# A change to a kernel

A Trainium2 kernel in raw Bass. Each change is traced through the code before it is run; then its result is given, and at the end why.

## The inputs

From the reference program:

~~~python
kernel_name = 'mk_flamingo_gated_d1_seqx_r4_c8a348'
~~~

The reference program's inputs, by name, type and shape:

~~~text
x: float32 [4, 512, 256]
ctx_1024: float32 [4, 512, 256]
g_xattn: float32 [1]
g_ffn: float32 [1]
L0_xattn_wq: float32 [1024, 256]
L0_xattn_wk: float32 [1024, 256]
L0_xattn_wv: float32 [1024, 256]
L0_xattn_wo: float32 [256, 1024]
L0_ffn_shared_up: float32 [2, 128, 256]
L0_ffn_shared_down: float32 [2, 256, 128]
L0_ffn_routed_up: float32 [16, 128, 256]
L0_ffn_routed_down: float32 [16, 256, 128]
L0_ffn_router_w: float32 [16, 256]
~~~

## The kernel

This version passes the check below. Parts that the changes do not touch are left out, as marked.

~~~python
from contextlib import ExitStack
import numpy as np
from concourse import mybir
F32 = mybir.dt.float32
F32R = mybir.dt.float32r
ALU = mybir.AluOpType
ACT = mybir.ActivationFunctionType
AX_X = mybir.AxisListType.X
P = 128
B, L, D = 4, 512, 256
H, DH, W = 16, 64, 64
HALF = DH // 2
ROPE_BASE = 10000.0
KC = D // P
TT = L // P
G = 4
GD = G * DH
GROUPS = H // G
UNITS = B * GROUPS
CHUNKS = UNITS * G
NS, NR, TOPK = 2, 16, 4
# ... lines 22 to 25 left out
MASKED = -1e30
PIECE = KC * D
WPIECES = 4 * GROUPS
# ... lines 29 to 32 left out
def build(nc, x_d, ctx_d, gx_d, gf_d, w_d, e_d, rw_d, cos_d, sin_d, mask_d, ident_d, out_d):
    with ExitStack() as ctx:
        def sb(name, shape, dt=F32):
            return ctx.enter_context(nc.sbuf_tensor(name, shape, dt))
        def sem(name):
            return ctx.enter_context(nc.semaphore(name))
# ... lines 39 to 42 left out
        xTh = [sb(f"xTh{i}", [P, KC, L], F32R) for i in range(2)]
        xTl = [sb(f"xTl{i}", [P, KC, L], F32R) for i in range(2)]
        craw = sb("craw", [P, KC, L])
        cos = sb("cos", [P, L])
        sin = sb("sin", [P, 2, L])
        mask = sb("mask", [P, 2, P])
        ident = sb("ident", [P, P])
# ... lines 50 to 55 left out
        gates_in = sb("gates_in", [P, 2])
        tg = sb("tg", [P, 2])
        rw = sb("rw", [P, KC, NR])
        rwh = sb("rwh", [P, KC, NR], F32R)
        rwl = sb("rwl", [P, KC, NR], F32R)
        sizes = dict(rot1=(2, 2, L), rot2=(2, 2, L), qT=(2, 2, L), kT=(2, 2, W + L),
                     v_al=(2, TT, GD), v_sh=(2, TT, GD))
        arena = sb("arena", [P, sum(int(np.prod(s)) for s in sizes.values())])
        cuts, at = {}, 0
        for name, (a, b, c) in sizes.items():
            cuts[name] = arena[:, at:at + a * b * c].rearrange("p (a b c) -> p a b c", a=a, b=b)
            at += a * b * c
        rot1, rot2 = cuts["rot1"], cuts["rot2"]
        qT, kT = cuts["qT"], cuts["kT"]
        v_al, v_sh = cuts["v_al"], cuts["v_sh"]
# ... lines 71 to 81 stand in the diff
        act_f = prob[:, :, :, :].rearrange("p a t c -> p a (t c)")
        lmax = sb("lmax", [P, TT])
        lex = sb("lex", [P, TT, NR])
        lexp = sb("lexp", [P, TT, NR])
# ... lines 86 to 89 left out
        rep = sb("rep", [P, TT, NR + SENT])
        gate = sb("gate", [P, TT, NR])
        gT = craw[0:NR, 0, :]
        gT_d = nc.dram_tensor("gate_scratch", (B, NR, L), F32).ap()
# ... lines 94 to 103 stand in the diff
        w_lo_v = sem("w_lo_v")
        w_lo_p = sem("w_lo_p")
        rw_hi, rw_lo = sem("rw_hi"), sem("rw_lo")
        c_hi, c_lo = sem("c_hi"), sem("c_lo")
        tg_done = sem("tg_done")
        ln_stat = sem("ln_stat")
        ln_rstd = sem("ln_rstd")
        ln_norm = sem("ln_norm")
        xT_pe, xT_hi, xT_lo = sem("xT_pe"), sem("xT_hi"), sem("xT_lo")
        qk_pe, qk_mul, qk_add = sem("qk_pe"), sem("qk_mul"), sem("qk_add")
        q_in = [sem(f"q_in{i}") for i in range(2)]
        k_in = [sem(f"k_in{i}") for i in range(2)]
# ... lines 116 to 123 stand in the diff
        r_pe, r_sub, r_exp, r_gate = sem("r_pe"), sem("r_sub"), sem("r_exp"), sem("r_gate")
        gT_pe, gT_out, gT_dram = sem("gT_pe"), sem("gT_out"), sem("gT_dram")
        gate_in = [sem(f"gate_in{i}") for i in range(NR)]
        up_pe, f_gelu, f_mul = sem("up_pe"), sem("f_gelu"), sem("f_mul")
        f_hi, f_lo, down_pe = sem("f_hi"), sem("f_lo"), sem("down_pe")
        z_out, out_done = sem("z_out"), sem("out_done")
        def slot(i):
# ... lines 131 to 138 stand in the diff
            b, g = divmod(u, GROUPS)
# ... lines 140 to 162 stand in the diff
                first = NS + 4 * (u - (UNITS - 2))
                jobs += [("w", expert_piece(e)) for e in range(first, first + 4)]
            steps.append((c, jobs))
        experts = [(b, e) for b in range(B) for e in range(NE)]
        N = len(experts)
        after = {n: [] for n in range(N + 2)}
        after[0] += [("w", expert_piece(e)) for e in range(NE - 4, NE)]
        for b in range(B - 1):
            for e, kind in ((1, "stat"), (2, "norm"), (4, "xT"), (7, "r"), (10, "gT")):
# ... lines 172 to 178 stand in the diff
        def banks(job):
            if job in ring_at:
# ... lines 181 to 193 stand in the diff
        def side(j):
            return 0 if j < B else (j - B) % 2
        def wait_w_lo(eng, i):
            if i < 3:
                eng.wait_ge(w_lo_v, i + 1)
            else:
                eng.wait_ge(w_lo_p, i - 2)
        def wait_slot_free(eng, i):
# ... lines 202 to 208 stand in the diff
            def load_piece(i):
                if i >= RAW:
                    sp.wait_ge(w_hi, i - RAW + 1)
                    wait_w_lo(sp, i - RAW)
                src = w_d[i] if i < WPIECES else e_d[i - WPIECES]
                sp.dma_start(raw[:, i % RAW, :], src).then_inc(in_raw[i % RAW], 16)
            def load_ctx(b):
                if b:
                    sp.wait_ge(c_lo, b)
                sp.dma_start(craw[:, :, :], ctx_d[b]).then_inc(in_ctx, 16)
            def lay_heads(u, is_k):
                i = 2 * u + is_k
                sp.wait_ge(qk_add, i + 1)
                if u >= 2:
                    sp.wait_ge(s_pe, G * (u - 1))
                if is_k and u < 2:
                    sp.wait_ge(pool_init, 1)
                for h in range(G):
                    for half in range(2):
                        row = (h % 2) * DH + half * HALF
                        dst = (kT[row:row + HALF, u % 2, h // 2, W:W + L] if is_k
                               else qT[row:row + HALF, u % 2, h // 2, :])
                        sp.dma_start(dst, rot1[h * HALF:(h + 1) * HALF, i % 2, half, :]
                                     ).then_inc((k_in if is_k else q_in)[u % 2], 16)
            def shift_values(u):
                sp.wait_ge(v_out, u + 1)
                sp.dma_start(v_sh[W:P, u % 2, :, :], v_al[0:W, u % 2, :, :]).then_inc(v_in[u % 2], 16)
                sp.dma_start(v_sh[0:W, u % 2, 1:TT, :],
                             v_al[W:P, u % 2, 0:TT - 1, :]).then_inc(v_in[u % 2], 16)
            def spread_gates(b):
                sp.wait_ge(gT_out, b + 1)
                sp.dma_start(gT_d[b], gT).then_inc(gT_dram, 16)
                sp.wait_ge(gT_dram, 16 * (b + 1))
                for r in range(NR):
                    if b:
                        sp.wait_ge(f_mul, (b - 1) * NR + r + 1)
                    elif r == 0:
# ... lines 246 to 259 stand in the diff
                sp.dma_start(x[:, b, :, :], x_d[b]).then_inc(in_x[b], 16)
            def store(b):
                sp.wait_ge(z_out, b + 1)
                sp.dma_start(out_d[b], x[:, b, :, :]).then_inc(out_done, 16)
            def do(job):
                kind, n = job
                if kind == "w" and n + RAW < WPIECES + NE:
                    load_piece(n + RAW)
                elif kind == "ctx" and n + 1 < B:
                    load_ctx(n + 1)
                elif kind in "qk":
                    lay_heads(n, kind == "k")
                elif kind == "v":
                    shift_values(n)
                elif kind == "gT":
                    spread_gates(n)
                elif kind == "z":
                    store(n)
            for job in jobs_a + [j for n in range(N + 2) for j in after[n]]:
                do(job)
            sp.wait_ge(out_done, 16 * B)
        @block.gpsimd
        def _(pool):
# ... lines 283 to 287 left out
            pool.memset(kT[:, :, :, 0:W], 0.0)
            pool.memset(v_sh[0:W, :, 0, :], 0.0)
# ... lines 290 to 292 left out
            def do(job):
                kind, n = job
                if kind == "w" and n >= 3:
                    pool.wait_ge(w_hi, n + 1)
                    pool.tensor_tensor(wl[:, slot(n), :], raw[:, n % RAW, :],
                                       wh[:, slot(n), :].bitcast(F32),
                                       ALU.subtract).then_inc(w_lo_p, 1)
                elif kind == "ctx":
                    pool.wait_ge(c_hi, n + 1)
                    pool.tensor_tensor(xTl[1][:, :, :], craw[:, :, :], xTh[1][:, :, :].bitcast(F32),
                                       ALU.subtract).then_inc(c_lo, 1)
                elif kind in "qk":
                    i = 2 * n + (kind == "k")
                    pool.wait_ge(qk_mul, i + 1)
                    pool.tensor_tensor(rot1[:, i % 2, :, :], rot1[:, i % 2, :, :],
                                       rot2[:, i % 2, :, :], ALU.add).then_inc(qk_add, 1)
                elif kind == "stat":
                    pool.wait_ge(ln_stat, n + 1)
                    link(pool.tensor_scalar(vare[:, :], mv[:, :, 1], EPS, None, ALU.add))
                    pool.tensor_tensor(rstd[:, :], vare[:, :], mhalf[:, :],
                                       ALU.pow).then_inc(ln_rstd, 1)
            for job in jobs_a + [j for n in range(N + 2) for j in after[n]]:
# ... lines 315 to 323 stand in the diff
                if job in ring_at:
                    act.activation(dst[:, :, :], both_banks(job)[:, :, :], ACT.Copy).then_inc(done, 1)
                else:
                    act.activation(dst[:, 0, :], two[0], ACT.Copy)
                    act.activation(dst[:, 1, :], two[1], ACT.Copy).then_inc(done, 1)
            def do(job):
                kind, n = job
                if kind == "w":
                    act.wait_ge(in_raw[n % RAW], 16 * (n // RAW + 1))
                    wait_slot_free(act, n)
                    act.activation(wh[:, slot(n), :], raw[:, n % RAW, :], ACT.Copy).then_inc(w_hi, 1)
                elif kind == "ctx":
                    act.wait_ge(in_ctx, 16 * (n + 1))
                    if n:
                        act.wait_ge(v_pe, GROUPS * n)
                    act.activation(xTh[1][:, :, :], craw[:, :, :], ACT.Copy).then_inc(c_hi, 1)
                elif kind == "xT":
                    round_bank_pair(xTh[side(n)], job, xT_pe, xT_hi)
# ... lines 342 to 356 stand in the diff
            def softmax_numerator(c):
                act.wait_ge(s_max, c + 1)
                if c >= 2:
                    act.wait_ge(p_pe, c - 1)
                for t in range(TT):
                    last = act.activation(prob[:, c % 2, t, :], sneg[:, c % 2, t, :], ACT.Exp,
                                          bias=nmax[:, c % 4, t:t + 1], scale=-1.0,
                                          accum_out=rsum[:, c % 4, t:t + 1])
# ... lines 365 to 380 stand in the diff
                act.wait_ge(up_pe, n + 1)
                if n >= 2:
                    act.wait_ge(f_lo, n - 1)
                act.activation(act_g[:, n % 2, :], ring[(n // 2) % 2][:, n % 2, :],
                               ACT.Gelu).then_inc(f_gelu, 1)
            def round_gated(n):
# ... lines 387 to 391 left out
                if n < 2:
                    act.wait_ge(y_pe, UNITS)
                else:
                    act.wait_ge(down_pe, n - 1)
                src = act_g if e < NS else act_f
                act.activation(oTh[:, n % 2, :], src[:, n % 2, :], ACT.Copy).then_inc(f_hi, 1)
# ... lines 398 to 405 left out
        def _(dve):
# ... lines 407 to 411 left out
            def rest_bank_pair(dst, hi, job, hi_done, done):
                dve.wait_ge(hi_done, job[1] + 1)
                two = banks(job)
                if job in ring_at:
                    dve.tensor_tensor(dst[:, :, :], both_banks(job)[:, :, :], hi[:, :, :].bitcast(F32),
                                      ALU.subtract).then_inc(done, 1)
                else:
                    dve.tensor_tensor(dst[:, 0, :], two[0], hi[:, 0, :].bitcast(F32), ALU.subtract)
                    dve.tensor_tensor(dst[:, 1, :], two[1], hi[:, 1, :].bitcast(F32),
                                      ALU.subtract).then_inc(done, 1)
            def statistics(j):
# ... lines 423 to 425 left out
                else:
                    dve.wait_ge(y_out, GROUPS * (b + 1))
# ... lines 428 to 433 left out
            def normalise(j):
# ... lines 435 to 437 left out
                for t in range(TT):
                    last = dve.tensor_scalar(xn[:, t, :], x[:, j % B, t, :], mv[:, t, 0:1],
                                             rstd[:, t:t + 1], ALU.subtract, ALU.mult)
                last.then_inc(ln_norm, 1)
            def rotate(job):
                kind, u = job
# ... lines 444 to 450 stand in the diff
                both = both_banks(job)
                dve.tensor_tensor(rot1[:, i % 2, :, :], both[:, :, :],
                                  cos[:, :].unsqueeze(1).to_broadcast([P, 2, L]), ALU.mult)
                dve.tensor_tensor(rot2[:, i % 2, :, :], both[:, ::-1, :], sin[:, :, :],
                                  ALU.mult).then_inc(qk_mul, 1)
            def router(b):
                job = ("r", b)
                logits = banks(job)[0][:, 0:TT * NR].rearrange("p (t e) -> p t e", t=TT)
                dve.wait_ge(r_pe, b + 1)
                link(dve.tensor_reduce(lmax[:, :], logits, AX_X, ALU.max))
                dve.tensor_tensor(lex[:, :, :], logits,
                                  lmax[:, :].unsqueeze(2).to_broadcast([P, TT, NR]),
                                  ALU.subtract).then_inc(r_sub, 1)
                dve.wait_ge(r_exp, b + 1)
                link(dve.tensor_reduce(lsum[:, :], lexp[:, :, :], AX_X, ALU.add))
                link(dve.reciprocal(linv[:, :], lsum[:, :]))
                if b == 0:
                    dve.wait_ge(pool_init, 1)
                link(dve.tensor_tensor(pr[:, :, 0:NR], lexp[:, :, :],
                                       linv[:, :].unsqueeze(2).to_broadcast([P, TT, NR]), ALU.mult))
# ... lines 471 to 479 left out
                dve.scalar_tensor_tensor(gate[:, :, :], rep[:, :, 0:NR], -1.5, pr[:, :, 0:NR],
                                         ALU.is_lt, ALU.mult).then_inc(r_gate, 1)
            def do(job):
                kind, n = job
                if kind == "w" and n < 3:
                    dve.wait_ge(w_hi, n + 1)
                    dve.tensor_tensor(wl[:, slot(n), :], raw[:, n % RAW, :],
                                      wh[:, slot(n), :].bitcast(F32), ALU.subtract
                                      ).then_inc(w_lo_v, 1)
                elif kind == "stat":
                    statistics(n)
                elif kind == "norm":
                    normalise(n)
                elif kind == "xT":
# ... lines 494 to 501 stand in the diff
                    if n:
                        dve.wait_ge(y_out, n)
                    else:
                        dve.wait_ge(tg_done, 1)
                    dve.scalar_tensor_tensor(x[:, b, :, :].rearrange("p t d -> p (t d)"),
                                             both_banks(job)[:, :, :].rearrange("p a n -> p (a n)"),
                                             tg[:, 0:1], x[:, b, :, :].rearrange("p t d -> p (t d)"),
                                             ALU.mult, ALU.add).then_inc(y_out, 1)
                elif kind == "r":
                    router(n)
                elif kind == "gT":
                    dve.wait_ge(gT_pe, n + 1)
                    if n:
                        dve.wait_ge(gT_dram, 16 * n)
                    dve.tensor_copy(gT, banks(job)[0][0:NR, :]).then_inc(gT_out, 1)
                elif kind == "z":
                    dve.wait_ge(down_pe, NE * (n + 1))
                    for i in range(2):
                        last = dve.scalar_tensor_tensor(
                            x[:, n, 2 * i:2 * i + 2, :].rearrange("p t d -> p (t d)"),
                            psS[i][:, :, :].rearrange("p t c -> p (t c)"), tg[:, 1:2],
                            x[:, n, 2 * i:2 * i + 2, :].rearrange("p t d -> p (t d)"),
                            ALU.mult, ALU.add)
# ... lines 525 to 530 stand in the diff
                    last = dve.tensor_tensor_reduce(sneg[:, c % 2, t, :], psS[c % 2][:, t, :],
# ... lines 532 to 564 stand in the diff
                b, e = experts[n]
                r = e - NS
                dve.wait_ge(f_gelu, n + 1)
                dve.wait_ge(gate_in[r], 16 * (b + 1))
                dve.wait_ge(f_hi, n - 1)
                dve.tensor_tensor(act_f[:, n % 2, :], act_g[:, n % 2, :], gate_bc[:, r, :],
                                  ALU.mult).then_inc(f_mul, 1)
            def rest_gated(n):
                b, e = experts[n]
                dve.wait_ge(f_hi, n + 1)
                src = act_g if e < NS else act_f
                dve.tensor_tensor(oTl[:, n % 2, :], src[:, n % 2, :], oTh[:, n % 2, :].bitcast(F32),
                                  ALU.subtract).then_inc(f_lo, 1)
# ... lines 578 to 585 left out
        def _(pe):
# ... lines 587 to 599 left out
            def claim(job):
                if job in ring_at:
                    if ring_at[job] >= 2:
# ... lines 603 to 609 stand in the diff
                    pe.wait_ge(xT_lo, B + job[1] + 1)
                elif job[0] == "gT":
                    pe.wait_ge(r_sub, job[1] + 1)
            def do(job):
                kind, n = job
                if kind not in in_ring:
                    return
                claim(job)
# ... lines 618 to 624 stand in the diff
                            last = pe.transpose(two[kc][:, t * P:(t + 1) * P],
                                                xn[:, t, kc * P:(kc + 1) * P], ident[:, :])
# ... lines 627 to 633 stand in the diff
                    else:
                        pe.wait_ge(c_lo, b + 1)
                    X = 0 if kind == "q" else 1
                    for half in range(2):
                        last = product(two[half], [cols(i, kc * D + half * P, P) for kc in range(KC)],
                                       [(xTh[X][:, kc, :], xTl[X][:, kc, :]) for kc in range(KC)])
# ... lines 640 to 646 stand in the diff
                        last = product(two[t // 2][:, (t % 2) * GD:(t % 2 + 1) * GD],
                                       [(xTh[1][:, kc, t * P:(t + 1) * P],
# ... lines 649 to 665 stand in the diff
                                        for j in range(2)],
                                       [cols(i, j * D, D) for j in range(2)])
                    last.then_inc(y_pe, 1)
                elif kind == "r":
                    pe.wait_ge(rw_lo, 1)
                    pe.wait_ge(xT_lo, B + n + 1)
                    X = side(B + n)
                    for t in range(TT):
                        last = product(two[0][:, t * NR:(t + 1) * NR],
                                       [(xTh[X][:, kc, t * P:(t + 1) * P],
                                         xTl[X][:, kc, t * P:(t + 1) * P]) for kc in range(KC)],
                                       [(rwh[:, kc, :], rwl[:, kc, :]) for kc in range(KC)])
                    last.then_inc(r_pe, 1)
                elif kind == "gT":
                    pe.wait_ge(r_gate, n + 1)
                    for t in range(TT):
                        last = pe.transpose(two[0][0:NR, t * P:(t + 1) * P], gate[:, t, :], ident[:, :])
                    last.then_inc(gT_pe, 1)
            def scores(c):
                u, h = divmod(c, G)
                rows = slice((h % 2) * DH, (h % 2) * DH + DH)
                if h == 0:
                    pe.wait_ge(q_in[u % 2], 16 * 2 * G * fillings(u))
                    pe.wait_ge(k_in[u % 2], 16 * 2 * G * fillings(u))
                if c >= 2:
                    pe.wait_ge(s_max, c - 1)
                for blk in range(L // W):
                    t, e = divmod(blk, 2)
                    last = pe.matmul(psS[c % 2][e * W:(e + 1) * W, t, :],
                                     qT[rows, u % 2, h // 2, blk * W:(blk + 1) * W],
                                     kT[rows, u % 2, h // 2, blk * W:(blk + 2) * W],
# ... lines 697 to 725 stand in the diff
                if c < CHUNKS:
# ... lines 727 to 734 stand in the diff
                b, e = experts[n]
                i = expert_piece(e)
                if b == 0:
# ... lines 738 to 743 left out
                if e == 0:
                    pe.wait_ge(xT_lo, B + b + 1)
                X = side(B + b)
                product(ring[(n // 2) % 2][:, n % 2, :], [cols(i, kc * P, P) for kc in range(KC)],
                        [(xTh[X][:, kc, :], xTl[X][:, kc, :]) for kc in range(KC)]
                        ).then_inc(up_pe, 1)
            def down(n):
# ... lines 751 to 753 left out
                if e == 0:
                    if b:
                        pe.wait_ge(z_out, b)
                    else:
                        pe.wait_ge(s_max, CHUNKS)
# ... lines 759 to 772 left out
def tables():
    freqs = (1.0 / np.float32(ROPE_BASE) ** (np.arange(0, DH, 2, dtype=np.float32) / np.float32(DH)))
    ang = np.arange(L, dtype=np.float32)[:, None] * freqs.astype(np.float32)[None, :]
    cos, sin = (np.ascontiguousarray(np.tile(f(ang).astype(np.float32).T, (G, 1))) for f in (np.cos, np.sin))
    r = np.arange(P)[:, None] % W
    c = np.arange(P)[None, :]
    seen = np.where(c < W, c >= r, c - W <= r)
    first = seen & ~((np.arange(P)[:, None] < W) & (c < W))
    mask = np.stack([np.where(m, 0.0, MASKED) for m in (first, seen)], 1).astype(np.float32)
    return cos, np.ascontiguousarray(np.stack([-sin, sin], 1)), mask, np.eye(P, dtype=np.float32)
def kernel(x, ctx_1024, g_xattn, g_ffn, L0_xattn_wq, L0_xattn_wk, L0_xattn_wv, L0_xattn_wo,
# ... lines 784 to 787 left out
    def a(v):
        return np.asarray(v)
    xt = a(x).reshape(B, TT, P, D).transpose(0, 2, 1, 3)
    ct = a(ctx_1024).reshape(B, L, KC, P).transpose(0, 3, 2, 1)
    wq, wk = (a(w).reshape(GROUPS, G, HALF, 2, KC, P).transpose(0, 5, 4, 3, 1, 2).reshape(GROUPS, P, PIECE)
# ... lines 793 to 799 stand in the diff
    e = np.concatenate([up, down], 2)
    rw = a(L0_ffn_router_w).reshape(NR, KC, P).transpose(2, 1, 0)
    cos, sin, mask, ident = tables()
    arrays = dict(x=xt, ctx=ct, gx=a(g_xattn), gf=a(g_ffn), w=w, e=e, rw=rw, cos=cos, sin=sin,
                  mask=mask, ident=ident)
    arrays = {f"in_{k}": np.ascontiguousarray(v) for k, v in arrays.items()}
    nc = bacc.Bacc("TRN2", target_bir_lowering=False, num_devices=1)
    args = [nc.dram_tensor(k, v.shape, F32, kind="ExternalInput").ap() for k, v in arrays.items()]
    args.append(nc.dram_tensor("out", (B, P, TT, D), F32, kind="ExternalOutput").ap())
    build(nc, *args)
    got = run_bass_kernel_spmd(nc, [arrays], core_ids=[0]).results[0]["out"]
    return np.asarray(got).reshape(B, P, TT, D).transpose(0, 2, 1, 3).reshape(B, L, D)
~~~

## The check

Each version is built for the chip and then run in the instruction-level simulator with its race detector on. The run must end, and the outputs must be finite and agree with the reference within bounds. A version can fail by a data race, a semaphore race, a deadlock, NaN or inf, wrong values, a read of memory that it has not written, or a refusal by the build. The simulator fills memory that was never written with NaN and refuses most reads of bytes that still belong to an earlier tile. The race detector takes semaphore waits and drains, with what follows from them, as order. Queue order serves between TensorE's matmuls and transposes, except in the row-tile case below; on another engine it does not order a compute instruction's write after an earlier compute instruction's read, whatever the distance. It also counts as data races, when nothing orders them, two engines on one PSUM bank and 32-partition quadrant, reads included; two matmuls from different row tiles of one tiling mode into one bank and quadrant; and two Pool instructions in which different Q7 cores both read or both write the same 16 partitions, the cores being counted from each operand's start partition. A wait on an engine's compute instruction covers its earlier compute instructions. Most reads of SBUF or PSUM bytes last written under another tensor's name are refused, padding included.

## Change 1, to the kernel above

~~~diff
--- before.py
+++ after.py
@@ -71,11 +71,10 @@
         gate_bc = arena[:, 0:NR * L].rearrange("p (e n) -> p e n", e=NR)
         sneg = sb("sneg", [P, 2, TT, P])
         prob = sb("prob", [P, 2, TT, P])
-        pT = sb("pT", [P, 2, TT, P])
+        pT = sb("pT", [P, 4, TT, P])
         nmax = sb("nmax", [P, 4, TT])
         rsum = sb("rsum", [P, 4, TT])
         rinv = sb("rinv", [P, 2, TT])
-        att = sb("att", [P, 2, TT, GD])
         oTh = sb("oTh", [P, 2, L], F32R)
         oTl = sb("oTl", [P, 2, L], F32R)
         act_g = sneg[:, :, :, :].rearrange("p a t c -> p a (t c)")
@@ -94,10 +93,11 @@
         ring = [ctx.enter_context(nc.psum_tensor(f"ring{i}", [P, 2, L], F32)) for i in range(2)]
         psS = [ctx.enter_context(nc.psum_tensor(f"psS{i}", [P, TT, P], F32)) for i in range(2)]
         psT = ctx.enter_context(nc.psum_tensor("psT", [P, TT, P], F32))
-        psO = ctx.enter_context(nc.psum_tensor("psO", [P, 2, TT, DH], F32))
+        psO = ctx.enter_context(nc.psum_tensor("psO", [P, L], F32))
         in_x = [sem(f"in_x{b}") for b in range(B)]
         in_ctx = sem("in_ctx")
         in_raw = [sem(f"in_raw{i}") for i in range(RAW)]
+        in_ident, in_rope = sem("in_ident"), sem("in_rope")
         in_const = sem("in_const")
         pool_init = sem("pool_init")
         w_hi = sem("w_hi")
@@ -116,8 +116,8 @@
         v_pe, v_out = sem("v_pe"), sem("v_out")
         v_in = [sem(f"v_in{i}") for i in range(2)]
         s_pe, s_max, s_exp = sem("s_pe"), sem("s_max"), sem("s_exp")
+        s_inv, s_norm = sem("s_inv"), sem("s_norm")
         p_pe, p_out = sem("p_pe"), sem("p_out")
-        o_pe, o_inv, o_out = sem("o_pe"), sem("o_inv"), sem("o_out")
         oT_pe, oT_hi, oT_lo = sem("oT_pe"), sem("oT_hi"), sem("oT_lo")
         y_pe, y_out = sem("y_pe"), sem("y_out")
         dve_link, pool_link = sem("dve_link"), sem("pool_link")
@@ -131,8 +131,9 @@
             return i if i < NE else i - NE
         def expert_piece(e):
             return WPIECES + e
-        prologue = ([("stat", 0), ("w", 0), ("norm", 0), ("xT", 0), ("w", 1), ("q", 0), ("ctx", 0), ("w", 2),
-                     ("k", 0), ("v", 0)] + [("w", i) for i in range(3, 8)])
+        prologue = [("stat", 0), ("ctx", 0), ("w", 0), ("norm", 0), ("k", 0), ("w", 1), ("v", 0),
+                    ("xT", 0), ("w", 2), ("q", 0), ("w", 3), ("w", 4), ("w", 5), ("k", 1), ("v", 1),
+                    ("w", 6), ("w", 7)]
         steps = []
         for c in range(CHUNKS + 4):
             u, k = divmod(c, 4)
@@ -140,23 +141,25 @@
             jobs = []
             if k == 0 and u + 1 < UNITS:
                 jobs.append(("q", u + 1))
-            if k == 1 and u + 1 < UNITS:
-                jobs += [("k", u + 1), ("v", u + 1)]
+            if k == 1 and 1 <= u and u + 1 < UNITS:
+                jobs.append(("k", u + 1))
+            if k == 2 and g == 2 and b + 1 < B:
+                jobs.append(("xT", b + 1))
             if k == 2 and u >= 1:
-                jobs.append(("oT", u - 1))
-            if k == 2 and g == 2 and b + 1 < B:
-                jobs += [("xT", b + 1), ("ctx", b + 1)]
-            if k == 3 and u >= 1:
                 jobs.append(("y", u - 1))
+            if k == 3 and 1 <= u and u + 1 < UNITS:
+                jobs.append(("v", u + 1))
+            if k == 3 and g == 2 and b + 1 < B:
+                jobs.append(("ctx", b + 1))
             if u < 2 and k >= 2:
                 jobs += [("w", 8 + 4 * u + 2 * (k - 2)), ("w", 9 + 4 * u + 2 * (k - 2))]
             if k == 3 and g == 1 and b + 1 < B:
                 jobs.append(("stat", b + 1))
             if k == 0 and g == 2 and b + 1 < B:
                 jobs.append(("norm", b + 1))
-            jobs += {(UNITS - 2, 2): [("stat", B)], (UNITS - 2, 3): [("norm", B)],
-                     (UNITS - 1, 0): [("xT", B)], (UNITS - 1, 1): [("r", 0)],
-                     (UNITS - 1, 3): [("gT", 0)]}.get((u, k), [])
+            jobs += {(UNITS - 3, 1): [("stat", B)], (UNITS - 3, 3): [("norm", B)],
+                     (UNITS - 2, 1): [("xT", B)], (UNITS - 2, 2): [("r", 0)],
+                     (UNITS - 1, 0): [("gT", 0)]}.get((u, k), [])
             if (u, k) == (UNITS - 4, 0):
                 jobs += [("w", expert_piece(e)) for e in range(NS)]
             if k == 0 and u >= UNITS - 2:
@@ -172,7 +175,7 @@
                 after[b * NE + e].append((kind, b + 1 + (B if kind in ("stat", "norm", "xT") else 0)))
         for b in range(B):
             after[b * NE + NE + 1].append(("z", b))
-        in_ring = ("xT", "q", "k", "v", "oT", "y", "r", "gT")
+        in_ring = ("xT", "q", "k", "v", "y", "r", "gT")
         jobs_a = [j for jobs in [prologue] + [jobs for _, jobs in steps] for j in jobs]
         ring_jobs = [j for j in jobs_a if j[0] in in_ring]
         ring_at = {j: n for n, j in enumerate(ring_jobs)}
@@ -181,13 +184,13 @@
                 r = ring[ring_at[job] % 2]
                 return [r[:, 0, :], r[:, 1, :]]
             return [psT[:, :, :].rearrange("p t c -> p (t c)"),
-                    psO[:, :, :, :].rearrange("p a t d -> p (a t d)")]
+                    psO[:, :]]
         def both_banks(job):
             return ring[ring_at[job] % 2]
         def released(job):
             kind, n = job
             return {"xT": (xT_lo, n + 1), "q": (qk_mul, 2 * n + 1), "k": (qk_mul, 2 * n + 2),
-                    "v": (v_out, n + 1), "oT": (oT_lo, n + 1), "y": (y_out, n + 1),
+                    "v": (v_out, n + 1), "y": (y_out, n + 1),
                     "r": (r_sub, n + 1), "gT": (gT_out, n + 1)}[kind]
         def fillings(u):
             return u // 2 + 1
@@ -202,7 +205,7 @@
             if i >= NE:
                 g, m = divmod(slot(i), 4)
                 eng.wait_ge(y_pe if m == 3 else v_pe, (B - 1) * GROUPS + g + 1)
-        consts = 16 * 7
+        consts = 16 * 4
         block = ctx.enter_context(nc.Block())
         @block.sync
         def _(sp):
@@ -246,14 +249,17 @@
                         sp.wait_ge(s_pe, CHUNKS)
                     sp.dma_start(gate_bc[:, r, :],
                                  gT_d[b, r].partition_broadcast(P)).then_inc(gate_in[r], 16)
+            load_ctx(0)
             sp.dma_start(x[:, 0, :, :], x_d[0]).then_inc(in_x[0], 16)
-            sp.dma_start(ident[:, :], ident_d).then_inc(in_const, 16)
-            for i in range(3):
-                load_piece(i)
-            load_ctx(0)
+            load_piece(0)
+            sp.dma_start(ident[:, :], ident_d).then_inc(in_ident, 16)
+            load_piece(1)
+            load_piece(2)
+            sp.dma_start(cos[:, :], cos_d).then_inc(in_rope, 16)
+            sp.dma_start(sin[:, :, :], sin_d).then_inc(in_rope, 16)
             load_piece(3)
-            for dst, src in ((cos[:, :], cos_d), (sin[:, :, :], sin_d), (mask[:, :, :], mask_d),
-                             (rw[:, :, :], rw_d), (gates_in[:, 0:1], gx_d.partition_broadcast(P)),
+            for dst, src in ((mask[:, :, :], mask_d), (rw[:, :, :], rw_d),
+                             (gates_in[:, 0:1], gx_d.partition_broadcast(P)),
                              (gates_in[:, 1:2], gf_d.partition_broadcast(P))):
                 sp.dma_start(dst, src).then_inc(in_const, 16)
             for b in range(1, B):
@@ -315,9 +321,6 @@
                 do(job)
         @block.scalar
         def _(act):
-            act.wait_ge(in_const, consts)
-            act.activation(tg[:, :], gates_in[:, :], ACT.Tanh).then_inc(tg_done, 1)
-            act.activation(rwh[:, :, :], rw[:, :, :], ACT.Copy).then_inc(rw_hi, 1)
             def round_bank_pair(dst, job, ready, done):
                 act.wait_ge(ready, job[1] + 1)
                 two = banks(job)
@@ -342,15 +345,11 @@
                 elif kind == "v":
                     act.wait_ge(v_pe, n + 1)
                     if n >= 2:
-                        act.wait_ge(o_pe, G * (n - 1))
+                        act.wait_ge(oT_pe, 2 * (n - 1))
                         act.wait_ge(v_in[n % 2], 32 * (fillings(n) - 1))
                     act.activation(v_al[:, n % 2, :, :].rearrange("p t d -> p (t d)"),
                                    both_banks(job)[:, :, :].rearrange("p a n -> p (a n)"),
                                    ACT.Copy).then_inc(v_out, 1)
-                elif kind == "oT":
-                    if n:
-                        act.wait_ge(y_pe, n)
-                    round_bank_pair(oTh, job, oT_pe, oT_hi)
                 elif kind == "r":
                     act.wait_ge(r_sub, n + 1)
                     act.activation(lexp[:, :, :], lex[:, :, :], ACT.Exp).then_inc(r_exp, 1)
@@ -365,16 +364,26 @@
                 last.then_inc(s_exp, 1)
             def copy_transposed(c):
                 act.wait_ge(p_pe, c + 1)
-                if c >= 2:
-                    act.wait_ge(o_pe, c - 1)
-                act.activation(pT[:, c % 2, :, :], psT[:, :, :], ACT.Copy).then_inc(p_out, 1)
+                if c >= 4:
+                    act.wait_ge(oT_pe, c // 2 - 1)
+                act.activation(pT[:, c % 4, :, :], psT[:, :, :], ACT.Copy).then_inc(p_out, 1)
+            def round_att(p):
+                act.wait_ge(oT_pe, p + 1)
+                if p >= 2:
+                    act.wait_ge(y_pe, p // 2)
+                act.activation(oTh[:, p % 2, :], psO[:, :], ACT.Copy).then_inc(oT_hi, 1)
             for job in prologue:
                 do(job)
+            act.wait_ge(in_const, consts)
+            act.activation(tg[:, :], gates_in[:, :], ACT.Tanh).then_inc(tg_done, 1)
+            act.activation(rwh[:, :, :], rw[:, :, :], ACT.Copy).then_inc(rw_hi, 1)
             for c, jobs in steps:
                 if 1 <= c <= CHUNKS:
                     copy_transposed(c - 1)
                 if c < CHUNKS:
                     softmax_numerator(c)
+                if c % 2 and 0 <= (c - 3) // 2 < CHUNKS // 2:
+                    round_att((c - 3) // 2)
                 for job in jobs:
                     do(job)
             def gelu(n):
@@ -444,7 +453,7 @@
                 i = 2 * u + (kind == "k")
                 dve.wait_ge(qk_pe, i + 1)
                 if i < 2:
-                    dve.wait_ge(in_const, consts)
+                    dve.wait_ge(in_rope, 32)
                 else:
                     dve.wait_ge((k_in if kind == "k" else q_in)[(u - 1) % 2],
                                 16 * 2 * G * fillings(u - 1))
@@ -494,8 +503,6 @@
                     rest_bank_pair(xTl[side(n)], xTh[side(n)], job, xT_hi, xT_lo)
                 elif kind in "qk":
                     rotate(job)
-                elif kind == "oT":
-                    rest_bank_pair(oTl, oTh, job, oT_hi, oT_lo)
                 elif kind == "y":
                     b = n // GROUPS
                     dve.wait_ge(y_pe, n + 1)
@@ -525,6 +532,8 @@
                     last.then_inc(z_out, 1)
             def score_max(c):
                 dve.wait_ge(s_pe, c + 1)
+                if c == 0:
+                    dve.wait_ge(in_const, consts)
                 if c >= 2:
                     dve.wait_ge(s_exp, c - 1)
                 for t in range(TT):
@@ -532,33 +541,31 @@
                                                     mask[:, min(t, 1), :], -SCALE, -MASKED * 1e3,
                                                     ALU.add, ALU.min, nmax[:, c % 4, t:t + 1])
                 last.then_inc(s_max, 1)
-            def divide(pair):
-                u, pp = divmod(pair, 2)
-                c = 2 * pair
-                dve.wait_ge(s_exp, c + 2)
-                if pair:
-                    dve.wait_ge(o_out, pair)
-                dve.reciprocal(rinv[:, :, :], rsum[:, c % 4:c % 4 + 2, :]).then_inc(o_inv, 1)
-                dve.wait_ge(o_pe, c + 2)
-                dve.wait_ge(o_inv, pair + 1)
-                if u >= 2:
-                    dve.wait_ge(oT_pe, u - 1)
-                for h in range(2):
-                    at = (2 * pp + h) * DH
-                    last = dve.tensor_tensor(att[:, u % 2, :, at:at + DH], psO[:, h, :, :],
-                                             rinv[:, h, :].unsqueeze(2).to_broadcast([P, TT, DH]),
-                                             ALU.mult)
-                last.then_inc(o_out, 1)
+            def divide(c):
+                dve.wait_ge(s_exp, c + 1)
+                if c:
+                    dve.wait_ge(s_norm, c)
+                dve.reciprocal(rinv[:, c % 2, :], rsum[:, c % 4, :]).then_inc(s_inv, 1)
+                dve.wait_ge(s_inv, c + 1)
+                dve.tensor_tensor(prob[:, c % 2, :, :], prob[:, c % 2, :, :],
+                                  rinv[:, c % 2, :].unsqueeze(2).to_broadcast([P, TT, P]),
+                                  ALU.mult).then_inc(s_norm, 1)
+            def rest_att(p):
+                dve.wait_ge(oT_hi, p + 1)
+                dve.tensor_tensor(oTl[:, p % 2, :], psO[:, :], oTh[:, p % 2, :].bitcast(F32),
+                                  ALU.subtract).then_inc(oT_lo, 1)
+            for job in prologue:
+                do(job)
             dve.wait_ge(rw_hi, 1)
             dve.tensor_tensor(rwl[:, :, :], rw[:, :, :], rwh[:, :, :].bitcast(F32),
                               ALU.subtract).then_inc(rw_lo, 1)
-            for job in prologue:
-                do(job)
             for c, jobs in steps:
+                if 1 <= c <= CHUNKS:
+                    divide(c - 1)
                 if c < CHUNKS:
                     score_max(c)
-                if c >= 3 and c % 2 and c - 2 < CHUNKS:
-                    divide((c - 2) // 2)
+                if c % 2 and 0 <= (c - 3) // 2 < CHUNKS // 2:
+                    rest_att((c - 3) // 2)
                 for job in jobs:
                     do(job)
             def gated(n):
@@ -603,7 +610,7 @@
                         pe.wait_ge(*released(ring_jobs[ring_at[job] - 2]))
                 elif job[0] == "xT":
                     pe.wait_ge(p_out, CHUNKS)
-                    pe.wait_ge(o_out, CHUNKS // 2)
+                    pe.wait_ge(oT_lo, CHUNKS // 2)
                     if job[1] > B + 1:
                         pe.wait_ge(gT_out, job[1] - B)
                 elif job[0] == "r":
@@ -618,7 +625,7 @@
                 two = banks(job)
                 if kind == "xT":
                     if n == 0:
-                        pe.wait_ge(in_const, consts)
+                        pe.wait_ge(in_ident, 16)
                     pe.wait_ge(ln_norm, n + 1)
                     for kc in range(KC):
                         for t in range(TT):
@@ -627,7 +634,7 @@
                     last.then_inc(xT_pe, 1)
                 elif kind in "qk":
                     b, g = divmod(n, GROUPS)
-                    i = 4 * g + (kind == "k")
+                    i = 4 * g + (0 if kind == "k" else 2)
                     weights(i)
                     if kind == "q":
                         pe.wait_ge(xT_lo, b + 1)
@@ -640,7 +647,7 @@
                     last.then_inc(qk_pe, 1)
                 elif kind == "v":
                     b, g = divmod(n, GROUPS)
-                    i = 4 * g + 2
+                    i = 4 * g + 1
                     weights(i)
                     pe.wait_ge(c_lo, b + 1)
                     for t in range(TT):
@@ -649,17 +656,10 @@
                                          xTl[1][:, kc, t * P:(t + 1) * P]) for kc in range(KC)],
                                        [cols(i, kc * D, D) for kc in range(KC)])
                     last.then_inc(v_pe, 1)
-                elif kind == "oT":
-                    pe.wait_ge(o_out, 2 * (n + 1))
-                    for j in range(2):
-                        for t in range(TT):
-                            last = pe.transpose(two[j][:, t * P:(t + 1) * P],
-                                                att[:, n % 2, t, j * P:(j + 1) * P], ident[:, :])
-                    last.then_inc(oT_pe, 1)
                 elif kind == "y":
                     i = 4 * (n % GROUPS) + 3
                     weights(i)
-                    pe.wait_ge(oT_lo, n + 1)
+                    pe.wait_ge(oT_lo, 2 * (n + 1))
                     for t in range(TT):
                         last = product(two[t // 2][:, (t % 2) * D:(t % 2 + 1) * D],
                                        [(oTh[:, j, t * P:(t + 1) * P], oTl[:, j, t * P:(t + 1) * P])
@@ -697,29 +697,32 @@
                                      start=True, stop=True)
                 last.then_inc(s_pe, 1)
             def transpose_probs(c):
-                pe.wait_ge(s_exp, c + 1)
+                pe.wait_ge(s_norm, c + 1)
                 if c:
                     pe.wait_ge(p_out, c)
                 for t in range(TT):
                     last = pe.transpose(psT[:, t, :], prob[:, c % 2, t, :], ident[:, :])
                 last.then_inc(p_pe, 1)
-            def values(c):
-                u, h = divmod(c, G)
-                pe.wait_ge(p_out, c + 1)
-                if h == 0:
+            def values(p):
+                u, pair = divmod(p, 2)
+                pe.wait_ge(p_out, 2 * p + 2)
+                if pair == 0:
                     pe.wait_ge(v_out, u + 1)
                     pe.wait_ge(v_in[u % 2], 32 * fillings(u))
-                if c == 0:
+                if p:
+                    pe.wait_ge(oT_lo, p)
+                else:
                     pe.wait_ge(pool_init, 1)
-                if c % 2 == 0 and c:
-                    pe.wait_ge(o_out, c // 2)
                 for blk in range(L // W):
                     t, e = divmod(blk, 2)
                     v = v_al if e else v_sh
-                    last = pe.matmul(psO[e * W:(e + 1) * W, c % 2, t, :],
-                                     pT[:, c % 2, t, e * W:(e + 1) * W],
-                                     v[:, u % 2, t, h * DH:(h + 1) * DH], start=True, stop=True)
-                last.then_inc(o_pe, 1)
+                    for h in range(2):
+                        head = 2 * pair + h
+                        last = pe.matmul(psO[h * DH:(h + 1) * DH, blk * W:(blk + 1) * W],
+                                         v[:, u % 2, t, head * DH:(head + 1) * DH],
+                                         pT[:, (2 * p + h) % 4, t, e * W:(e + 1) * W],
+                                         start=True, stop=True)
+                last.then_inc(oT_pe, 1)
             for job in prologue:
                 do(job)
             for c, jobs in steps:
@@ -727,8 +730,8 @@
                     scores(c)
                 if 1 <= c <= CHUNKS:
                     transpose_probs(c - 1)
-                if 2 <= c <= CHUNKS + 1:
-                    values(c - 2)
+                if c % 2 and 0 <= (c - 3) // 2 < CHUNKS // 2:
+                    values((c - 3) // 2)
                 for job in jobs:
                     do(job)
             def up(n):
@@ -793,7 +796,7 @@
               for w in (L0_xattn_wq, L0_xattn_wk))
     wv = a(L0_xattn_wv).reshape(GROUPS, GD, KC, P).transpose(0, 3, 2, 1).reshape(GROUPS, P, PIECE)
     wo = a(L0_xattn_wo).reshape(D, GROUPS, 2, P).transpose(1, 3, 2, 0).reshape(GROUPS, P, PIECE)
-    w = np.stack([wq, wk, wv, wo], 1).reshape(WPIECES, P, PIECE)
+    w = np.stack([wk, wv, wq, wo], 1).reshape(WPIECES, P, PIECE)
     up = np.concatenate([a(L0_ffn_shared_up), a(L0_ffn_routed_up)]).reshape(NE, P, KC, P)
     up = up.transpose(0, 3, 2, 1).reshape(NE, P, D)
     down = np.concatenate([a(L0_ffn_shared_down), a(L0_ffn_routed_down)]).transpose(0, 2, 1)
~~~

### Trace

1. Hunks in order.
- Buffers: `pT` goes from 2 to 4 slots (+4096 B per partition), `att` goes (-8192 B). `psO` becomes [P, L], still one bank.
- Semaphores: `in_ident`, `in_rope`, `s_inv`, `s_norm` added; `o_pe`, `o_inv`, `o_out` removed.
- `prologue` reordered, with k 0 before q 0 and k 1, v 1 added; `steps` placements changed; "oT" leaves `in_ring` and `released`.
- `consts` 7*16 to 4*16; SP load order; ident and cos/sin on their own semaphores.
- ScalarE: tanh and the router rounding move behind the prologue; `copy_transposed` uses c % 4; new `round_att`.
- DVE: `rotate` waits `in_rope`; `score_max(0)` waits `in_const`; `divide` per chunk on `prob`; new `rest_att`; rwl moves.
- PE: weight piece indices; `oT` job removed; `transpose_probs` waits `s_norm`; `values` per pair, output transposed.
- Host: `w` stacked as wk, wv, wq, wo.

2. Host order against indices. Pieces are now k=4g, v=4g+1, q=4g+2, o=4g+3. PE uses `4 * g + (0 if kind == "k" else 2)`, `4 * g + 1` and `+ 3`. These agree.

3. Constants. `in_const` receives mask, rw and two gates: 4 x 16 = 64 = `consts`. `in_rope` receives cos and sin: 32, matching `dve.wait_ge(in_rope, 32)`. `in_ident` receives 16, matching its wait. Counts close.

4. Is the new value matmul legal? The output is `psO[h * DH:(h + 1) * DH, 64 columns]`, the stationary operand is v with 128 partitions by 64 columns, and the moving operand is pT with 128 partitions by 64 columns. K=128 and the output starts at partition 0 or 64. Both halves use the full rows, so no two row tiles meet in a bank. The `first_mm` clearing of a quadrant's bits does no harm since each product is one matmul with start=True. Legal.

5. Prologue in DVE order. The list is stat 0, ctx 0, w 0, norm 0, k 0, w 1, v 0, xT 0, w 2, q 0, and so on. DVE has `elif kind in "qk": rotate(job)`, and rotate holds `i = 2 * u + (kind == "k")` and `dve.wait_ge(qk_pe, i + 1)`, both unchanged context lines. For ("k", 0): i = 1, so DVE waits for `qk_pe` >= 2. Question: who supplies two increments before this point?

6. `qk_pe` is incremented only by PE's q/k branch, `last.then_inc(qk_pe, 1)`. PE runs the ring jobs of the prologue in order: k 0, v 0, xT 0, q 0, k 1, v 1. After k 0 the value is 1. The second increment comes from q 0. In the old order q 0 came first, so k 0's wait of 2 matched its own product; that match is gone.

7. Can PE reach q 0 while DVE stands at k 0? ring_at is k 0 = 0, v 0 = 1, xT 0 = 2, q 0 = 3. Job v 0 calls `weights(1)`; its body is not printed. Leaving that aside, xT 0 has ring index 2, and `claim` does `pe.wait_ge(*released(ring_jobs[0]))`, where `released(("k", 0))` is `(qk_mul, 2 * n + 2)` = (qk_mul, 2). `qk_mul` is incremented only by `rotate`, and none has finished: value 0. PE stops at xT 0 at the latest.

8. A second edge closes the same cycle. Even without the ring claim, q 0 on PE has `pe.wait_ge(xT_lo, b + 1)`, and `xT_lo` for job xT 0 is incremented by DVE's `rest_bank_pair`, which stands after k 0 in DVE's program. DVE needs q 0 from PE, q 0 needs xT 0's low part from DVE, and DVE is in order. No outside increment breaks this.

9. Even if rotate were passed, the `qk_mul` count has the same fault: rotate k 0 would leave `qk_mul` = 1, while Pool's `pool.wait_ge(qk_mul, i + 1)` for k 0 asks for 2 and the claim by xT 0 asks for 2. SP's `sp.wait_ge(qk_add, i + 1)` also asks for 2. The whole q/k numbering assumes q before k within a unit.

10. Does anything race before the stop? SP loads ctx, x 0, w 0, ident and the rest into separate destinations. ScalarE's ctx 0 waits `in_ctx` >= 16, Pool's ctx 0 waits `c_hi` >= 1, PE's k 0 waits `c_lo` >= 1. ScalarE w 0 waits `in_raw[0]` >= 16; DVE w 0 waits `w_hi` >= 1. The k 0 product writes ring[0], which nobody reads yet. No unordered pair appears in the printed lines.

11. Would the build refuse first? SBUF shrinks by 4096 B, PSUM stays at 8 banks (ring 4, psS 2, psT 1, psO 1), and semaphores grow by one net. `divide` reads and writes SBUF fp32 on DVE in place with a broadcast scale, which is ordinary. `rest_att` has one PSUM input, psO, and one SBUF input, which the one-PSUM-input rule allows.

12. Remaining places, briefly. `values(p)` waits `oT_lo` >= p before overwriting psO, and `rest_att(p-1)` itself waited `oT_hi`, so both readers are covered. `pT` slot reuse: chunk c = 4 waits `oT_pe` >= 1, which is pair 0, the reader of slots 0 and 1. `round_att(2)` waits `y_pe` >= 1, and y 0 is issued at step 6, before step 7. `divide(c)` writes prob after `s_exp`, and the transpose waits `s_norm`. ScalarE refills prob for c >= 2 after `p_pe` >= c-1, which follows that chain. v slots: unit 2 waits `oT_pe` >= 2, all of unit 0. These close.

13. Weighing. The blockage in steps 5 to 8 is certain on every schedule, comes within the first few jobs, and rests on printed lines only. Forecast: DVE waits for `qk_pe` >= 2 at value 1, PE waits behind it, the other engines drain into waits, and the run is expected to end as a deadlock.

Verdict before the run: it deadlocks (chance of passing: 2 in 100).

### Result

The version deadlocked.

~~~text
DeadlockException: Deadlock detected!
simulate(): machine quiescent with 29 timeline(s) still parked — deadlock:
  core 0 I-2138: parked on SemWait { wait: SyncWait { sync_type: semaphore, id: 127, ant_name: Some("qk_pe"), wait_mode: sem_ge_imm, wait_value: Some(2), wait_reg: None }, receive_overhead_ns: 11 }
  core 0 I-3758: parked on SemWait { wait: SyncWait { sync_type: semaphore, id: 114, ant_name: Some("w_lo_v"), wait_mode: sem_ge_imm, wait_value: Some(2), wait_reg: None }, receive_overhead_ns: 12 }
  core 0 I-678: parked on SemWait { wait: SyncWait { sync_type: semaphore, id: 128, ant_name: Some("qk_mul"), wait_mode: sem_ge_imm, wait_value: Some(2), wait_reg: None }, receive_overhead_ns: 35 }
[cut]
~~~

## Trying a fix

Steps 5 to 9 found this fault: I-2138 is DVE at `qk_pe` >= 2, I-678 parks at `qk_mul` >= 2, and I-3758 lacks `w_lo_v` 2 behind DVE; the message is cut. Counts must follow k0, q0, k1, q1, then q before k, while `i % 2` stays by kind.

~~~diff
--- before.py
+++ after.py
@@ -190,7 +190,10 @@
         def released(job):
             kind, n = job
-            return {"xT": (xT_lo, n + 1), "q": (qk_mul, 2 * n + 1), "k": (qk_mul, 2 * n + 2),
+            return {"xT": (xT_lo, n + 1), "q": (qk_mul, qk_count("q", n)),
+                    "k": (qk_mul, qk_count("k", n)),
                     "v": (v_out, n + 1), "y": (y_out, n + 1),
                     "r": (r_sub, n + 1), "gT": (gT_out, n + 1)}[kind]
+        def qk_count(kind, u):
+            return 2 * u + 1 + ((kind == "k") == (u >= 2))
         def fillings(u):
             return u // 2 + 1
@@ -222,5 +225,5 @@
             def lay_heads(u, is_k):
                 i = 2 * u + is_k
-                sp.wait_ge(qk_add, i + 1)
+                sp.wait_ge(qk_add, qk_count("k" if is_k else "q", u))
                 if u >= 2:
                     sp.wait_ge(s_pe, G * (u - 1))
@@ -310,5 +313,5 @@
                 elif kind in "qk":
                     i = 2 * n + (kind == "k")
-                    pool.wait_ge(qk_mul, i + 1)
+                    pool.wait_ge(qk_mul, qk_count(kind, n))
                     pool.tensor_tensor(rot1[:, i % 2, :, :], rot1[:, i % 2, :, :],
                                        rot2[:, i % 2, :, :], ALU.add).then_inc(qk_add, 1)
@@ -452,5 +455,5 @@
                 kind, u = job
                 i = 2 * u + (kind == "k")
-                dve.wait_ge(qk_pe, i + 1)
+                dve.wait_ge(qk_pe, qk_count(kind, u))
                 if i < 2:
                     dve.wait_ge(in_rope, 32)
~~~

The counts become 1, 2, 3, 4 for k0, q0, k1, q1, and 5, 6 for q2, k2, matching the order of issue at every printed wait and in the ring claims. Slots of `rot1` still alternate by kind, so the DMA waits for reuse stay right. The risk is a second fault behind the early stop, in left-out lines such as `weights` or in the moved router jobs. The printed waits close, so a pass is likely. Chance of passing: 84 in 100.

The patched version passed the check.

The run confirms that the recounted waits let the program end with correct outputs; the patched version was not run on a chip. The patch cures the fault: each wait names the count its own job reaches. It gives up nothing of the change and adds no order. The `u >= 2` in `qk_count` is tied by hand to the order of `prologue` and `steps`, so moving those jobs again means mending it. In issue order the slots of `rot1` do not strictly alternate, since q 1 and q 2 follow each other in slot 0; the reuse waits stay right because each kind keeps its own slot and `rotate` waits for the DMAs of the same kind of the unit before. No run tested the four hunks singly.

## Why change 1 failed

The deciding rule comes from the code: a shared count identifies a job only while the jobs raise it in the numbered order. Before the change, every unit issued q ahead of k, on every engine, and that order alone made the targets in `rotate`, Pool's add, `lay_heads` and `released` true. A chip would hang too; the Trainium skill's page "Debugging Trainium Hangs" lists unsatisfiable semaphore waits as a cause.

The trace in hindsight. The forecast was right, and steps 5, 6 and 8 decided it. Step 7 left `weights(1)` open because its body is not printed; the parked `w_lo_v` wait makes v 0 the likely place where PE stopped, which fits "at the latest". Step 9 named the same numbering fault in `qk_mul` and `qk_add`; the patched version recounts both. Recounted: four constants give 64, `in_rope` gives 32, SBUF changes by 4096 - 8192 = -4096 B, and semaphores by 4 - 3 = +1.

To carry over. When a change reorders jobs whose kinds share one counting semaphore, recompute each wait target from the new issue order, on every engine that waits on that semaphore. Then check that the missing increment does not sit behind the waiting engine's own later work.
